# A change to a kernel

A Trainium2 kernel in Tile. Each change is traced through the code before it is run; then its result is given, and at the end why.

## The inputs

The reference program's inputs, by name, type and shape:

~~~text
L0_attn_x: float32 [2, 2048, 256]
L0_attn_lambdas: float32 [6, 1, 1, 256]
L0_attn_k_A: float32 [256, 64]
L0_attn_k_B: float32 [64, 256]
L0_attn_g_A: float32 [256, 128]
L0_attn_g_B: float32 [128, 256]
L0_attn_w_A: float32 [256, 64]
L0_attn_w_B: float32 [64, 256]
L0_attn_w_miu: float32 [1, 1, 256]
L0_attn_a_A: float32 [256, 64]
L0_attn_a_B: float32 [64, 256]
L0_attn_a_time: float32 [1, 1, 256]
L0_attn_x_A: float32 [256, 192]
L0_attn_x_B: float32 [6, 32, 256]
L0_attn_x_miu: float32 [1, 1, 256]
L0_attn_x_time: float32 [4, 64]
L0_attn_gn_gamma: float32 [256]
L0_attn_gn_beta: float32 [256]
L0_attn_rW: float32 [256, 256]
L0_attn_kW: float32 [256, 256]
L0_attn_vW: float32 [256, 256]
L0_attn_oW: float32 [256, 256]
L0_ffn_wi: float32 [1024, 256]
L0_ffn_bi: float32 [1024]
L0_ffn_wo: float32 [256, 1024]
L0_ffn_bo: float32 [256]
L0_ffn_lora_A: float32 [8, 16, 256]
L0_ffn_lora_B: float32 [8, 1024, 16]
L0_ffn_gate_w: float32 [8, 256]
L0_ffn_gate_b: float32 [8]
~~~

## The kernel

This version passes the check below.

~~~python
import heapq
import math
from contextlib import ExitStack
import concourse.bass as bass
import concourse.tile as tile
from concourse import mybir
from concourse.masks import make_identity
from concourse._compat import with_exitstack
F32 = mybir.dt.float32
U8 = mybir.dt.uint8
AF = mybir.ActivationFunctionType
ALU = mybir.AluOpType
AX = mybir.AxisListType
P = 128
B, T, C = 2, 2048, 256
H, HS = 4, 64
DFF, E, R = 1024, 8, 16
L = 64
SUP = 256
NK = SUP // (B * L)
NCH = SUP // L
LEVELS = [1, 2, 4, 8, 16, 32]
LMAX = LEVELS[-1]
LN_EPS = 1e-5
GN_EPS = 1e-5 * H
DW = 66
LOG_TINY = -87.3365
CV = {"lam": 0, "x_miu": 6, "w_miu": 7, "a_time": 8, "x_time": 9}
@with_exitstack
def timemix_gated_by_lora_experts(ctx: ExitStack, tc: tile.TileContext, a: dict, out: bass.AP):
    nc = tc.nc
    PS = bass.MemoryType.PSUM
    const = ctx.enter_context(tc.tile_pool(name="const", bufs=1))
    wp = ctx.enter_context(tc.tile_pool(name="weights", bufs=1))
    hold = ctx.enter_context(tc.tile_pool(name="hold", bufs=1))
    sb2 = ctx.enter_context(tc.tile_pool(name="sb2", bufs=2))
    sb1 = ctx.enter_context(tc.tile_pool(name="sb1", bufs=1))
    ps_f = ctx.enter_context(tc.tile_pool(name="ps_f", bufs=4, space=PS))
    ps_inv = ctx.enter_context(tc.tile_pool(name="ps_inv", bufs=1, space=PS))
    ps_ch = ctx.enter_context(tc.tile_pool(name="ps_ch", bufs=1, space=PS))
    def psf(name):
        return ps_f.tile([P, 512], F32, tag="f", name=name)
    def t512(tag, name, bufs=None):
        return sb2.tile([P, 2, SUP], F32, tag=tag, name=name, bufs=bufs)
    ET = mybir.EngineType
    ctx.enter_context(tc.manual_schedule(engines={ET.PE, ET.DVE, ET.Activation, ET.Pool}))
    matmul = nc.tensor.matmul
    def transpose(out, in_):
        nc.tensor.transpose(out, in_, ident)
    xin = a["x"].rearrange("(b n k p) c -> b n p k c", b=B, k=NK, p=L)
    xout = out.rearrange("b (n k p) c -> b n p k c", k=NK, p=L)
    NBLK = B * T // SUP
    xs_t = {}
    def half(b):
        return slice(L * b, L * b + L)
    def load_x(i):
        if i < NBLK and i not in xs_t:
            t = sb2.tile([P, NK, C], F32, tag="x", name=f"x{i}", bufs=6)
            for b in range(B):
                nc.sync.dma_start(out=t[half(b)], in_=xin[b, i])
            xs_t[i] = t
    load_x(0)
    TURNS = 12
    AT = {
        "stats": 6.6, "root_x": 10.45, "inv_x": 10.49, "xn": 10.7, "xTp": 11.65, "dx": 11.7, "xm": 11.8, "lgp": 0.4,
        "mixp": 0.42, "top": 1.5, "gt": 2.2, "rank": 2.7, "ex": 3.2, "vsum": 3.7, "mix12": 2.3, "mix04": 3.4,
        "mix35": 4.3, "rp": 4.4, "wkp": 5.4, "vp": 6.4, "kp": 7.4, "ssp": 8.4, "dec": 8.7, "ggp": 9.4,
        "root_k": 10.45, "kn": 10.6, "av": 10.9, "rk": 11.9, "bop": 12.5, "eye": -0.2, "query2": 1.7, "key2": 1.72,
        "query4": 3.7, "key4": 3.72, "query8": 5.7, "key8": 5.72, "query16": 7.7, "key16": 7.72, "query32": 9.7,
        "key32": 9.72, "BT0": -0.3, "BT1": 1.4, "ysum": 5.9, "gmean": 6.5, "ysq": 7.8, "gvar": 8.6, "root_y": 10.45,
        "inv_y": 10.5, "scale": 10.8, "gp": 11.8, "ygp": 12.85, "op": 13.6, "la": -0.9, "first": 0.4, "last": 0.95,
    }
    PROFILE = [1, 1, 0.7, 1, 0.7, 1.2, 1.2, 0.8, 1.2, 1.8, 1, 1]
    cvec = const.tile([P, 2, 10], F32, name="cvec")
    nc.sync.dma_start(out=cvec, in_=a["cvec"].rearrange("(m p) j -> p m j", p=P))
    gateb = const.tile([P, E], F32, name="gateb")
    nc.sync.dma_start(out=gateb, in_=a["gate_b"].partition_broadcast(P))
    def weight(name, rows=P):
        src = a[name]
        k, n = src.shape[0] // rows, src.shape[1]
        t = wp.tile([rows, k, n], F32, name=f"w_{name}")
        nc.sync.dma_start(out=t, in_=src.rearrange("(k p) n -> p k n", p=rows))
        return t
    lgT = weight("lgT")
    xA = weight("x_A")
    xB = weight("x_B", 96)
    rWT = weight("rWT")
    lBT = weight("lBT")
    wiT = weight("wiT")
    load_x(1)
    vWT = weight("vWT")
    gA = weight("g_A")
    wkA = weight("wkA")
    aA = weight("a_A")
    aB = wp.tile([P, C], F32, name="w_a_B")
    for b in range(2):
        nc.sync.dma_start(out=aB[half(b)], in_=a["a_B"])
    kWT = weight("kWT")
    wkB = weight("wkB")
    woT = weight("woT")
    gB = weight("g_B")
    oWT = weight("oWT")
    biT = const.tile([P, DFF // P], F32, name="biT")
    nc.sync.dma_start(out=biT, in_=a["bi"].rearrange("(k p) -> p k", p=P), allow_slow_non_contiguous=True)
    gamma = const.tile([P, C], F32, name="gamma")
    nc.sync.dma_start(out=gamma, in_=a["gn_gamma"].partition_broadcast(P))
    beta = const.tile([P, C], F32, name="beta")
    nc.sync.dma_start(out=beta, in_=a["gn_beta"].partition_broadcast(P))
    bo2 = const.tile([P, C], F32, name="bo2")
    nc.sync.dma_start(out=bo2, in_=a["bo"].partition_broadcast(P))
    ident = const.tile([P, P], F32, name="ident")
    make_identity(nc, ident)
    eye = const.tile([P, L], F32, name="eye")
    for b in range(B):
        nc.vector.tensor_copy(eye[half(b)], ident[half(b), half(b)])
    ones = const.tile([P, P], F32, name="ones")
    nc.gpsimd.memset(ones, 1.0)
    lower = const.tile([P, E, E], F32, name="lower")
    nc.gpsimd.memset(lower, 1.0)
    nc.gpsimd.affine_select(out=lower, in_=lower, compare_op=ALU.is_gt, fill=0.0, base=0,
                            pattern=[[1, E], [-1, E]], channel_multiplier=0)
    mask = const.tile([P, len(LEVELS), LMAX], U8, name="mask")
    maskT = const.tile([P, len(LEVELS), LMAX], U8, name="maskT")
    def constants():
        at = -TURNS + 2.96
        yield at
        for t in STbuf:
            nc.gpsimd.memset(t, 0.0)
        for t in Dbuf + M1buf:
            nc.vector.memset(t, 0.0)
            at += 1
            yield at
        nc.vector.tensor_scalar(bo2, bo2, 2.0, None, ALU.mult)
        nc.gpsimd.memset(xtsel, 0.0)
        for c in range(2):
            for par in range(2):
                rows = slice(64 * par, 64 * par + 64)
                nc.vector.tensor_copy(xtsel[rows, c, 2 * c + par : 2 * c + par + 1],
                                      cvec[rows, c, CV["x_time"] : CV["x_time"] + 1])
        for m, second in ((mask, 0), (maskT, 1)):
            mf = hold.tile([P, len(LEVELS) * LMAX], F32, name=f"mf{second}")
            nc.gpsimd.memset(mf, 1.0)
            for li, h in enumerate(LEVELS):
                n, lo = LMAX // h, second * h
                for b in range(B):
                    mv = mf[half(b), li * LMAX : (li + 1) * LMAX].rearrange("p (n h) -> p n h", h=h)
                    nc.gpsimd.affine_select(out=mv, in_=mv, compare_op=ALU.is_ge, fill=0.0, base=-lo,
                                            pattern=[[-2 * h, n], [0, h]], channel_multiplier=1)
                    nc.gpsimd.affine_select(out=mv, in_=mv, compare_op=ALU.is_ge, fill=0.0, base=lo + h - 1,
                                            pattern=[[2 * h, n], [0, h]], channel_multiplier=-1)
                if li % 3 == 2:
                    at += 0.5
                    yield at
            nc.vector.tensor_copy(m, mf.rearrange("p (l c) -> p l c", c=LMAX))
    def mask_of(m, li, h, k):
        n = LMAX // h
        v = m[:, li, :].rearrange("p (n h) -> p n h", h=h)
        return v.unsqueeze(1).broadcast_to([P, k, n, h])
    def runs(ap, h, which):
        d = len(ap.shape)
        if d == 2:
            return ap.rearrange("p (n w h) -> p n w h", w=2, h=h)[:, :, which, :]
        return ap.rearrange("p m (n w h) -> p m n w h", w=2, h=h)[:, :, :, which, :]
    xtsel = const.tile([P, 2, H], F32, name="xtsel")
    def cv(name, c, j=0):
        k = CV[name] + j
        return cvec[:, c, k : k + 1]
    Dbuf = [hold.tile([P, 2, 8 * NK, DW], F32, name=f"D{j}") for j in range(2)]
    M1buf = [hold.tile([P, NK * H, L], F32, name=f"M1_{j}") for j in range(2)]
    STbuf = [hold.tile([P, 2, B, L], F32, name=f"ST_{j}") for j in range(2)]
    first = hold.tile([P, 2, NCH, L], F32, name="first")
    nc.gpsimd.memset(first, 0.0)
    xT_last = [first]
    data = {}
    state = [0]
    count = {"M1": 0}
    def take(bufs, kind):
        count[kind] += 1
        return bufs[count[kind] % len(bufs)]
    TILES = 0.2
    def norm(i):
        base = TURNS * (i - 2)
        yield base
        load_x(i + 1)
        yield base + AT["stats"]
        q = data[i] = {}
        xt = q["x"] = xs_t.pop(i)
        st = sb1.tile([P, NK, 6], F32, tag="bst", name=f"bst{i}")
        mv = sb1.tile([P, NK, 2], F32, tag="bmv", name=f"bmv{i}")
        for k in range(NK):
            nc.vector.bn_stats(st[:, k, :], xt[:, k, :])
        for k in range(NK):
            nc.vector.bn_aggr(mv[:, k, :], st[:, k, :])
        off = sb1.tile([P, NK], F32, tag="off", name=f"off{i}")
        nc.vector.tensor_scalar(off, mv[:, :, 0], -1.0, None, ALU.mult)
        rstd = sb1.tile([P, NK], F32, tag="rstd", name=f"rstd{i}")
        nc.vector.tensor_scalar(rstd, mv[:, :, 1], LN_EPS, None, ALU.add)
        yield base + AT["root_x"]
        nc.scalar.activation(rstd, rstd, AF.Sqrt)
        yield base + AT["inv_x"]
        nc.vector.reciprocal(rstd, rstd)
        nc.gpsimd.tensor_mul(off, off, rstd)
        yield base + AT["xn"]
        xn = sb1.tile([P, NK, C], F32, tag="xn", name=f"xn{i}")
        for k in range(NK):
            nc.scalar.activation(xn[:, k, :], xt[:, k, :], AF.Identity, scale=rstd[:, k : k + 1],
                                 bias=off[:, k : k + 1])
        yield base + AT["xTp"]
        xTp = psf(f"xTp{i}").rearrange("p (c t) -> p c t", c=2)
        for c in range(2):
            for k in range(NK):
                transpose(xTp[:, c, k * P : (k + 1) * P], xn[:, k, c * P : (c + 1) * P])
        xT = q["xT"] = sb2.tile([P, 2, SUP], F32, tag="xT", name=f"xT{i}", bufs=3)
        nc.scalar.copy(xT, xTp)
        yield base + AT["dx"]
        dx = q["dx"] = sb1.tile([P, 2, SUP], F32, tag="dx", name=f"dx{i}")
        xj = xT.rearrange("p c (j t) -> p c j t", t=L)
        dj = dx.rearrange("p c (j t) -> p c j t", t=L)
        xm_, dm = xT.rearrange("p c (j t) -> p (c j) t", t=L), dx.rearrange("p c (j t) -> p (c j) t", t=L)
        nc.gpsimd.tensor_sub(dm[:, :, 1:], xm_[:, :, 0 : L - 1], xm_[:, :, 1:])
        nc.gpsimd.tensor_sub(dj[:, :, B:, 0:1], xj[:, :, 0 : NCH - B, L - 1 : L], xj[:, :, B:, 0:1])
        before = xT_last[0]
        nc.gpsimd.tensor_sub(dj[:, :, 0:B, 0:1], before[:, :, NCH - B :, L - 1 : L], xj[:, :, 0:B, 0:1])
        xT_last[0] = xj
        yield base + AT["xm"]
        xm = q["xm"] = sb1.tile([P, 2, SUP], F32, tag="xm", name=f"xm{i}")
        for c in range(2):
            nc.vector.scalar_tensor_tensor(xm[:, c, :], dx[:, c, :], cv("x_miu", c), xTp[:, c, :],
                                           ALU.mult, ALU.add)
    def front(i):
        base = TURNS * (i - 1)
        yield base + AT["lgp"]
        q = data[i]
        xT, xm, dx = q["xT"], q["xm"], q["dx"]
        lgp = psf(f"lgp{i}")[:, : NK * (P + E)].rearrange("p (k r) -> p k r", k=NK)
        for k in range(NK):
            for c in range(2):
                matmul(lgp[:, k, :], xT[:, c, k * P : (k + 1) * P], lgT[:, c, :], start=(c == 0), stop=(c == 1))
        low = q["low"] = sb2.tile([P, NK, P], F32, tag="low", name=f"low{i}", bufs=3)
        nc.scalar.copy(low, lgp[:, :, 0:P])
        lg = sb1.tile([P, NK, E], F32, tag="lg", name=f"lg{i}")
        nc.vector.tensor_tensor(lg, lgp[:, :, P:], gateb.unsqueeze(1).broadcast_to([P, NK, E]), ALU.add)
        yield base + AT["mixp"]
        mixp = psf(f"mixp{i}").rearrange("p (m t) -> p m t", m=2)
        for m in range(2):
            for c in range(2):
                matmul(mixp[:96, m, :], xA[:, c, m * 96 : (m + 1) * 96], xm[:, c, :],
                       start=(c == 0), stop=(c == 1))
        mix = sb1.tile([96, 2, SUP], F32, tag="mix", name=f"mix{i}")
        nc.scalar.activation(mix, mixp[:96], AF.Tanh)
        q["mix"] = mix
        yield base + AT["top"]
        mx = sb1.tile([P, NK], F32, tag="mx", name=f"mx{i}")
        nc.vector.tensor_reduce(mx, lg, AX.X, ALU.max)
        for k in range(NK):
            nc.vector.tensor_scalar(lg[:, k, :], lg[:, k, :], mx[:, k : k + 1], LOG_TINY,
                                    ALU.subtract, ALU.max)
        ex = sb1.tile([P, NK, E], F32, tag="ex", name=f"ex{i}")
        ey = sb1.tile([P, NK, E], F32, tag="ey", name=f"ey{i}")
        nc.scalar.activation(ex, lg, AF.Sigmoid)
        nc.scalar.activation(ey, lg, AF.Sigmoid, scale=-1.0)
        gt = sb1.tile([P, NK, E, E], F32, tag="gt", name=f"gt{i}")
        eq = sb1.tile([P, NK, E, E], F32, tag="eq", name=f"eq{i}")
        nc.gpsimd.tensor_sub(eq, lg.unsqueeze(2).broadcast_to([P, NK, E, E]), lg.unsqueeze(3).broadcast_to([P, NK, E, E]))
        yield base + AT["gt"]
        nc.vector.tensor_scalar(gt, eq, 0.0, None, ALU.is_gt)
        nc.vector.tensor_scalar(eq, eq, 0.0, None, ALU.is_equal)
        nc.gpsimd.tensor_mul(eq, eq, lower.unsqueeze(1).broadcast_to([P, NK, E, E]))
        nc.gpsimd.tensor_add(gt, gt, eq)
        yield base + AT["rank"]
        rank = sb1.tile([P, NK, E], F32, tag="rank", name=f"rank{i}")
        nc.vector.tensor_reduce(rank, gt, AX.X, ALU.add)
        oh = q["oh"] = sb2.tile([P, NK, 2, E], F32, tag="oh", name=f"oh{i}")
        for s in range(2):
            nc.vector.tensor_scalar(oh[:, :, s, :], rank, float(s), None, ALU.is_equal)
        yield base + AT["ex"]
        nc.vector.reciprocal(ey, ey)
        nc.gpsimd.tensor_mul(ex, ex, ey)
        chosen = sb1.tile([P, NK, E], F32, tag="chosen", name=f"chosen{i}")
        nc.vector.tensor_scalar(chosen, rank, 2.0, None, ALU.is_lt)
        nc.gpsimd.tensor_mul(chosen, chosen, ex)
        yield base + AT["vsum"]
        den = sb1.tile([P, NK], F32, tag="den", name=f"den{i}")
        nc.vector.tensor_reduce(den, ex, AX.X, ALU.add)
        nc.vector.reciprocal(den, den)
        vsum = q["vsum"] = sb2.tile([P, NK], F32, tag="vsum", name=f"vsum{i}", bufs=5)
        nc.vector.tensor_reduce(vsum, chosen, AX.X, ALU.add)
        nc.gpsimd.tensor_mul(vsum, vsum, den)
    def mixes(i):
        base = TURNS * (i - 1)
        yield base + AT["mix12"]
        q = data[i]
        xT, dx = q["xT"], q["dx"]
        mix = q["mix"]
        def mixed(*groups):
            mp = [psf(f"miu{i}_{g}").rearrange("p (c t) -> p c t", c=2) for g in groups]
            for c in range(2):
                for g, p in zip(groups, mp):
                    r0, m = 32 * (g % 3), g // 3
                    matmul(p[:, c, :], xB[r0 : r0 + 32, m, c * P : (c + 1) * P], mix[r0 : r0 + 32, m, :],
                           start=True, stop=True)
            xds = []
            for g, p in zip(groups, mp):
                xd = t512("ta", f"xd{i}_{g}", 6)
                for c in range(2):
                    nc.vector.scalar_tensor_tensor(xd[:, c, :], p[:, c, :], cv("lam", c, g), dx[:, c, :],
                                                   ALU.add, ALU.mult)
                nc.gpsimd.tensor_add(xd, xd, xT)
                xds.append(xd)
            return xds
        def project(w, src, name):
            p = psf(name).rearrange("p (c t) -> p c t", c=2)
            for co in range(2):
                for c in range(2):
                    matmul(p[:, co, :], w[:, c, co * P : (co + 1) * P], src[:, c, :],
                           start=(c == 0), stop=(c == 1))
            return p
        AR = q["AR"] = sb2.tile([P, 2, 516], F32, tag="AR", name=f"AR{i}")
        BK = q["BK"] = sb2.tile([P, 2, 2 * SUP], F32, tag="BK", name=f"BK{i}")
        rv = AR[:, 1, 1:513].rearrange("p (c t) -> p c t", c=2)
        av = AR[:, 0, 0:512].rearrange("p (c t) -> p c t", c=2)
        bv = BK[:, 0, :].rearrange("p (c t) -> p c t", c=2)
        kv = BK[:, 1, :].rearrange("p (c t) -> p c t", c=2)
        xw, xk = mixed(1, 2)
        yield base + AT["mix04"]
        xr, xa = mixed(0, 4)
        yield base + AT["mix35"]
        xv, xg = mixed(3, 5)
        yield base + AT["rp"]
        nc.scalar.copy(rv, project(rWT, xr, f"rp{i}"))
        yield base + AT["wkp"]
        wkp = psf(f"wkp{i}")[:, :SUP]
        for c in range(2):
            for j, src in ((0, xw), (1, xk)):
                matmul(wkp[half(j), :], wkA[:, c, half(j)], src[:, c, :], start=(c == 0), stop=(c == 1))
        wk = sb1.tile([P, SUP], F32, tag="wk", name=f"wk{i}")
        nc.scalar.activation(wk, wkp, AF.Tanh)
        aap = psf(f"aap{i}")[:, :P]
        for c in range(2):
            for j in range(2):
                matmul(aap[half(j), :], aA[:, c, :], xa[:, c, j * P : (j + 1) * P], start=(c == 0), stop=(c == 1))
        aa = sb1.tile([P, P], F32, tag="aa", name=f"aa{i}")
        nc.scalar.copy(aa, aap)
        yield base + AT["vp"]
        vp = psf(f"vp{i}").rearrange("p (k c) -> p k c", k=NK)
        for k in range(NK):
            for c in range(2):
                matmul(vp[:, k, :], xv[:, c, k * P : (k + 1) * P], vWT[:, c, :],
                       start=(c == 0), stop=(c == 1))
        V = q["V"] = sb2.tile([P, NK, C], F32, tag="V", name=f"V{i}")
        nc.scalar.copy(V, vp)
        yield base + AT["kp"]
        kp = ps_ch.tile([P, 2, 512], F32, tag="ch", name=f"kp{i}")
        for co in range(2):
            for c in range(2):
                matmul(kp[:, co, 0:SUP], kWT[:, c, co * P : (co + 1) * P], xk[:, c, :], start=(c == 0), stop=False)
        zp = psf(f"zp{i}").rearrange("p (c t) -> p c t", c=2)
        for co in range(2):
            for dst, j in ((zp[:, co, :], 0), (kp[:, co, 0:SUP], 1)):
                matmul(dst, wkB[half(j), 0, co * P : (co + 1) * P], wk[half(j), :], start=(j == 0), stop=True)
        agp = [psf(f"agp{i}")[:, 0 : 2 * P].rearrange("p (c t) -> p c t", c=2), kp[:, :, SUP : SUP + P]]
        for co in range(2):
            for j in range(2):
                matmul(agp[j][:, co, :], aB[half(j), co * P : (co + 1) * P], aa[half(j), :], start=True, stop=True)
        kp = kp[:, :, 0:SUP]
        ksq = sb1.tile([P, 2, SUP], F32, tag="ksq", name=f"ksq{i}")
        nc.scalar.activation(ksq, kp, AF.Square)
        dec = q["dec"] = sb2.tile([P, 2 * SUP], F32, tag="dec", name=f"dec{i}")
        dec3 = dec.rearrange("p (c t) -> p c t", c=2)
        for co in range(2):
            nc.scalar.activation(dec3[:, co, :], zp[:, co, :], AF.Sigmoid, bias=cv("w_miu", co))
        ag = sb1.tile([P, 2, SUP], F32, tag="ag", name=f"ag{i}")
        for j in range(2):
            for co in range(2):
                nc.scalar.activation(ag[:, co, j * P : (j + 1) * P], agp[j][:, co, :], AF.Sigmoid,
                                     bias=cv("a_time", co))
        kraw = sb1.tile([P, 2, SUP], F32, tag="kraw", name=f"kraw{i}")
        nc.scalar.copy(kraw, kp)
        yield base + AT["ssp"]
        ssp = psf(f"ssp{i}")[:, :SUP]
        for c in range(2):
            matmul(ssp, ones, ksq[:, c, :], start=(c == 0), stop=(c == 1))
        rn = sb1.tile([P, SUP], F32, tag="rn", name=f"rn{i}")
        nc.vector.tensor_scalar(rn, ssp, 1e-24, None, ALU.max)
        nc.vector.reciprocal(rn, rn)
        yield base + AT["dec"]
        nc.vector.tensor_scalar(dec, dec, 2.0**-114, math.exp(-0.5), ALU.max, ALU.mult)
        yield base + AT["ggp"]
        ggp = psf(f"ggp{i}")[:, :SUP]
        for c in range(2):
            matmul(ggp, gA[:, c, :], xg[:, c, :], start=(c == 0), stop=(c == 1))
        gg = q["gg"] = sb2.tile([P, SUP], F32, tag="gg", name=f"gg{i}", bufs=3)
        nc.scalar.activation(gg, ggp, AF.Tanh)
        yield base + AT["root_k"]
        nc.scalar.activation(rn, rn, AF.Sqrt)
        sq = t512("ta", f"sq{i}", 6)
        nc.scalar.activation(sq, dec3, AF.Sqrt)
        yield base + AT["kn"]
        kn = t512("ta", f"kn{i}", 6)
        nc.gpsimd.tensor_mul(kn, kraw, rn.unsqueeze(1).broadcast_to([P, 2, SUP]))
        nc.gpsimd.tensor_mul(kv, kn, sq)
        yield base + AT["av"]
        nc.scalar.mul(av, kn, -1.0)
        nc.vector.scalar_tensor_tensor(bv, ag, 2.0, kn, ALU.mult, ALU.mult)
        yield base + AT["rk"]
        rk = t512("ta", f"rk{i}", 6)
        nc.gpsimd.tensor_mul(rk, kn, rv)
        yield base + AT["bop"]
        bop = psf(f"bop{i}")[:, : NK * H].rearrange("p (k h) -> p k h", h=H)
        for k in range(NK):
            for c in range(2):
                matmul(bop[:, k, :], rk[:, c, k * P : (k + 1) * P], xtsel[:, c, :],
                       start=(c == 0), stop=(c == 1))
        bon = q["bon"] = sb2.tile([P, NK * H], F32, tag="bon", name=f"bon{i}", bufs=3)
        nc.vector.tensor_copy(bon, bop.rearrange("p k h -> p (k h)"))
    def levels(i):
        base = TURNS * i
        yield base + AT["eye"]
        q = data[i]
        AR, BK = q["AR"], q["BK"]
        D = q["D"] = Dbuf[i % 2]
        X = sb1.tile([P, NK * H, L], F32, tag="X", name=f"X{i}")
        Z = q["Z"] = sb2.tile([P, NK * H, L], F32, tag="Z", name=f"Z{i}")
        def blocks():
            for k in range(NK):
                for pair in range(2):
                    for b in range(B):
                        for par in range(2):
                            yield k, pair, b, par, half(par), ((pair * NK + k) * B + b) * L
        def products(li, h):
            levp = [psf(f"lev{i}_{h}_{par}").rearrange("p (m q n h) -> p m q n h", m=4 * NK, q=2, h=h)
                    for par in range(2)]
            for key in range(2):
                for k, pair, b, par, rows, c0 in blocks():
                    matmul(levp[par][half(b), (k * 2 + pair) * 2 + key], BK[rows, key, c0 : c0 + L],
                           runs(AR[rows, :, c0 : c0 + L], h, 1), start=True, stop=True)
            return levp
        def take_products(li, h, levp):
            for par in range(2):
                nc.vector.copy_predicated(
                    runs(D[:, par, :, 0:L], h, 1), mask_of(mask, li, h, 8 * NK),
                    levp[par].rearrange("p m q n h -> p (m q) n h"))
        def last_queries():
            lp = [psf(f"last{i}_{par}")[:, 0 : 4 * NK].unsqueeze(2) for par in range(2)]
            for key in range(2):
                for k, pair, b, par, rows, c0 in blocks():
                    matmul(lp[par][half(b), (k * 2 + pair) * 2 + key, :], BK[rows, key, c0 : c0 + L],
                           AR[rows, 1, c0 + L : c0 + L + 1], start=True, stop=True)
            for par in range(2):
                nc.vector.tensor_copy(
                    D[:, par].rearrange("p (m q) v -> p m q v", q=2)[:, :, 1, L : L + 1], lp[par])
        def decay_on(h):
            np_ = SUP // h
            bpv = q["bp"].rearrange("p (n w) -> p n w", w=2)
            first = bpv[:, :, 0:1].unsqueeze(1).broadcast_to([P, 2, np_, h])
            second = bpv[:, :, 1:2].unsqueeze(1).broadcast_to([P, 2, np_, h])
            if h > 1:
                yield TURNS * i + AT[f"query{h}"]
            qa = runs(AR[:, :, 0 : 2 * SUP], h, 1)
            nc.vector.tensor_tensor(qa, qa, first, ALU.mult)
            if h > 1:
                yield TURNS * i + AT[f"key{h}"]
            ka = runs(BK, h, 0)
            nc.gpsimd.tensor_mul(ka, ka, second)
            nbp = sb2.tile([P, np_], F32, tag=f"bp{2 * h}", name=f"bp{i}_{2 * h}", bufs=3 if h == LMAX else 1)
            nc.gpsimd.tensor_mul(nbp, bpv[:, :, 0], bpv[:, :, 1])
            q["bp"] = nbp
        def each():
            for e in range(H):
                for k in range(NK):
                    for b in range(B):
                        yield e, k, b, k * H + e
        def inv_tile(name):
            t = ps_inv.tile([P, NK, 512], F32, tag="inv", name=name).rearrange("p k (e v) -> p (k e) v", e=H)
            return t[:, :, 0:LMAX], t[:, :, LMAX : LMAX + L]
        def by_run(t, h):
            return t.rearrange("p m (n h) -> p m n h", h=h)
        def first_inverse():
            nt = ps_inv.tile([P, 2, 512], F32, tag="inv", name=f"n{i}")[:, :, 0 : NK * 2 * LMAX]
            nt = nt.rearrange("p z (m n) -> p z m n", n=LMAX)
            for k, pair, b, par, rows, c0 in blocks():
                matmul(nt[half(b), par, k * 2 + pair, :], AR[rows, 0, c0 : c0 + L],
                       runs(BK[rows, 0, c0 : c0 + L], 1, 0).squeeze(2), start=True, stop=True)
            for par in range(2):
                xv = X.rearrange("p (m z) (n w) -> p z m n w", z=2, w=2)[:, par, :, :, 0]
                nc.vector.copy_predicated(xv, maskT[:, 0, :].unsqueeze(1).broadcast_to([P, NK * 2, LMAX]),
                                          nt[:, par])
        def transposed(zt):
            for e, k, b, m in each():
                matmul(zt[half(b ^ k), m], X[half(b), m, :], eye[half(b)], start=True, stop=True)
        def inverse1(li, h, m1):
            m1 = by_run(m1, h)
            for e, k, b, m in each():
                matmul(m1[half(b ^ k), m], D[half(b), e % 2, (k * 2 + e // 2) * 4, 0:L],
                       runs(X[half(b), m, :], h, 0), start=True, stop=True)
        def inverse2(li, h, xp):
            xp, M1 = by_run(xp, h), q["M1"]
            for e, k, b, m in each():
                matmul(xp[half(b), m], Z[half(b ^ k), m, :], runs(M1[half(b ^ k), m, :], h, 0),
                       start=True, stop=True)
        def take_inverse(li, h, xp):
            nc.vector.copy_predicated(runs(X, h, 0), mask_of(maskT, li, h, NK * H), by_run(xp, h))
        def last_inverse(li, h, zp):
            zp, M1 = by_run(zp, h), q["M1"]
            for e, k, b, m in each():
                matmul(zp[half(b), m], M1[half(b), m, :], runs(Z[half(b), m, :], h, 1),
                       start=True, stop=True)
            nc.vector.copy_predicated(runs(Z, h, 1), mask_of(mask, li, h, NK * H), zp)
        q["bp"] = q["dec"]
        nc.gpsimd.tensor_copy(X, eye.unsqueeze(1).broadcast_to([P, NK * H, L]))
        yield base + TILES
        levp = products(0, 1)
        first_inverse()
        yield from decay_on(1)
        take_products(0, 1, levp)
        yield base + 1 + TILES
        levp = products(1, 2)
        zt = inv_tile(f"zt{i}_1")[1]
        transposed(zt)
        nc.scalar.copy(Z, zt)
        take_products(1, 2, levp)
        yield from decay_on(2)
        for li, h in list(enumerate(LEVELS))[1:]:
            yield base + 2 * li + TILES
            m1, zt = inv_tile(f"m1p{i}_{h}")
            inverse1(li, h, m1)
            if h > 2:
                transposed(zt)
            M1 = q["M1"] = take(M1buf, "M1")
            nc.scalar.copy(runs(M1, h, 0), by_run(m1, h))
            if h > 2:
                nc.scalar.copy(Z, zt)
            yield base + 2 * li + 1 + TILES
            if h < LMAX:
                levp = products(li + 1, 2 * h)
                xp = inv_tile(f"x{i}_{h}")[0]
                inverse2(li, h, xp)
                take_inverse(li, h, xp)
                take_products(li + 1, 2 * h, levp)
                yield from decay_on(2 * h)
            else:
                last_queries()
                lastr = AR[:, 1, 1:513].rearrange("p (m t) -> p m t", t=L)[:, :, L - 1 : L]
                last_inverse(li, h, inv_tile(f"z{i}_{h}")[0])
                nc.gpsimd.tensor_tensor(lastr, lastr, q["bp"].unsqueeze(2), ALU.mult)
    def chunks(i):
        base = TURNS * (i + 1)
        yield base - 1 + TILES
        q = data[i]
        AR, BK, V, xt = q["AR"], q["BK"], q["V"], q["x"]
        D, Z = q["D"], q["Z"]
        bpk = q["bp"].rearrange("p (a k b) -> p a k b", a=2, k=NK)
        Y = sb2.tile([P, NK, C], F32, tag="Y", name=f"Y{i}")
        YS = sb1.tile([P, NK, C], F32, tag="YS", name=f"YS{i}")
        BT = [None] * NK
        def of_head(ap, e):
            return ap[:, e * L : (e + 1) * L]
        def pair_matrix(k, b, par, pair, key, query):
            return D[half(b), par, ((k * 2 + pair) * 2 + key) * 2 + query, query : query + L]
        def ch_tile(name):
            return ps_ch.tile([P, 2, 512], F32, tag="ch", name=name)
        def by_pair(ap):
            return ap.rearrange("p z (a j) -> p z a j", a=2)
        def like(ap):
            return ap.rearrange("p (a z j) -> p z a j", a=2, z=2)
        def keys_by_token(k):
            BTp = psf(f"BTp{i}_{k}").rearrange("p (a y s) -> p a y s", a=2, y=2)
            for pair in range(2):
                c0 = (pair * NK + k) * B * L
                for key in range(2):
                    transpose(BTp[:, pair, key, :], BK[:, key, c0 : c0 + P])
            BT[k] = sb2.tile([P, 2, 2, P], F32, tag="BT", name=f"BT{i}_{k}")
            nc.scalar.copy(BT[k], BTp)
        KH = NK * H
        def heads(t):
            return t.rearrange("p k (h j) -> p (k h) j", j=HS)
        def per_head(t):
            return t.unsqueeze(2).broadcast_to([P, KH, HS])
        def bonus():
            bonb = q["bonb"] = sb1.tile([P, NK, C], F32, tag="bonb", name=f"bonb{i}")
            nc.gpsimd.tensor_mul(heads(bonb), heads(V), per_head(q["bon"]))
            nc.gpsimd.tensor_add(bonb, bonb, beta.unsqueeze(1).broadcast_to([P, NK, C]))
        rvp = ch_tile(f"rvp{i}")[:, :, 0:C]
        for k in range(NK):
            for e in range(H):
                for b in range(B):
                    matmul(of_head(rvp[half(b ^ k), k], e), pair_matrix(k, b, e % 2, e // 2, 1, 0),
                           of_head(V[half(b), k, :], e), start=True, stop=True)
        RV = sb1.tile([P, NK, C], F32, tag="RV", name=f"RV{i}")
        nc.scalar.copy(RV, rvp)
        yield base + AT["BT0"]
        keys_by_token(0)
        for k in range(NK):
            yield base + 3 * k + TILES
            S = STbuf[state[0] % 2]
            Sn = STbuf[(state[0] + 1) % 2]
            state[0] += 1
            sa = ch_tile(f"sa{i}_{k}")
            for query, flip in ((0, k), (1, 0)):
                dst = by_pair(sa[:, :, query * P : (query + 1) * P])
                for pair in range(2):
                    for b in range(B):
                        for par in range(2):
                            c0 = ((pair * NK + k) * B + b) * L + query
                            matmul(dst[half(b ^ flip), par, pair, :], AR[half(par), query, c0 : c0 + L],
                                   S[half(par), pair, b, :], start=True, stop=True)
            rhs = sb1.tile([P, C], F32, tag="rhs", name=f"rhs{i}_{k}")
            nc.vector.tensor_tensor(like(rhs), by_pair(sa[:, :, 0:P]), like(RV[:, k, :]), ALU.add)
            nc.scalar.copy(like(YS[:, k, :]), by_pair(sa[:, :, P : 2 * P]))
            yield base + 3 * k + 1 + TILES
            up = ch_tile(f"up{i}_{k}")[:, 0, 0:C]
            for e in range(H):
                for b in range(B):
                    matmul(of_head(up[half(b)], e), Z[half(b ^ k), k * H + e, :], of_head(rhs[half(b ^ k)], e),
                           start=True, stop=True)
            U = sb1.tile([P, C], F32, tag="U", name=f"U{i}_{k}")
            nc.scalar.copy(U, up)
            if k == 0:
                yield base + AT["BT1"]
                keys_by_token(1)
                bonus()
            yield base + 3 * k + 2 + TILES
            uv = ch_tile(f"uv{i}_{k}")
            sp = by_pair(uv[:, :, 0:P])
            for pair in range(2):
                for key, val in ((1, V[:, k, :]), (0, U)):
                    for par in range(2):
                        for b in range(B):
                            matmul(sp[half(par), b, pair, :], BT[k][half(b), pair, key, half(par)],
                                   of_head(val[half(b)], 2 * pair + par), start=(key == 1), stop=(key == 0))
            yp = uv[:, :, P : P + C]
            for e in range(H):
                for key, val in ((1, V[:, k, :]), (0, U)):
                    for b in range(B):
                        matmul(of_head(yp[half(b), b], e), pair_matrix(k, b, e % 2, e // 2, key, 1),
                               of_head(val[half(b)], e), start=(key == 1), stop=(key == 0))
            for pair in range(2):
                for b in range(B):
                    nc.vector.scalar_tensor_tensor(Sn[:, pair, b, :], S[:, pair, b, :], bpk[:, pair, k, b : b + 1],
                                                   sp[:, b, pair, :], ALU.mult, ALU.add)
            for b in range(B):
                nc.scalar.copy(Y[half(b), k, :], yp[half(b), b])
        yield base + AT["ysum"]
        nc.gpsimd.tensor_add(Y, Y, YS)
        yield base + AT["gmean"]
        gmean = sb1.tile([P, KH], F32, tag="gmean", name=f"gmean{i}")
        nc.vector.tensor_reduce(gmean, heads(Y), AX.X, ALU.add)
        nc.vector.scalar_tensor_tensor(heads(Y), per_head(gmean), -1.0 / HS, heads(Y), ALU.mult, ALU.add)
        yield base + AT["ysq"]
        ysq = t512("tc", f"ysq{i}")
        nc.scalar.activation(ysq, Y, AF.Square)
        yield base + AT["gvar"]
        gvar = sb1.tile([P, KH], F32, tag="gvar", name=f"gvar{i}")
        nc.vector.tensor_reduce(gvar, heads(ysq), AX.X, ALU.add)
        nc.vector.tensor_scalar(gvar, gvar, 1.0 / HS, GN_EPS, ALU.mult, ALU.add)
        yield base + AT["root_y"]
        nc.scalar.activation(gvar, gvar, AF.Sqrt)
        yield base + AT["inv_y"]
        nc.vector.reciprocal(gvar, gvar)
        for k in range(NK):
            for e in range(H):
                y = of_head(Y[:, k, :], e)
                nc.scalar.mul(y, y, gvar[:, k * H + e : k * H + e + 1])
        yield base + AT["scale"]
        nc.gpsimd.tensor_mul(Y, Y, gamma.unsqueeze(1).broadcast_to([P, NK, C]))
        nc.gpsimd.tensor_add(Y, Y, q["bonb"])
        yield base + AT["gp"]
        gp = psf(f"gp{i}").rearrange("p (k c) -> p k c", k=NK)
        for k in range(NK):
            matmul(gp[:, k, :], q["gg"][:, k * P : (k + 1) * P], gB[:, 0, :], start=True, stop=True)
        nc.vector.tensor_tensor(Y, Y, gp, ALU.mult)
        yield base + AT["ygp"]
        ygp = psf(f"ygp{i}").rearrange("p (c t) -> p c t", c=2)
        for c in range(2):
            for k in range(NK):
                transpose(ygp[:, c, k * P : (k + 1) * P], Y[:, k, c * P : (c + 1) * P])
        yg = t512("tc", f"yg{i}")
        nc.scalar.copy(yg, ygp)
        yield base + AT["op"]
        op = psf(f"op{i}").rearrange("p (k c) -> p k c", k=NK)
        for k in range(NK):
            for c in range(2):
                matmul(op[:, k, :], yg[:, c, k * P : (k + 1) * P], oWT[:, c, :],
                       start=(c == 0), stop=(c == 1))
        gate = q["gate"]
        for k in range(NK):
            nc.vector.scalar_tensor_tensor(gate[:, k, :], op[:, k, :], q["vsum"][:, k : k + 1], gate[:, k, :],
                                           ALU.mult, ALU.mult)
        nc.gpsimd.tensor_add(xt, xt, gate)
        for b in range(B):
            nc.sync.dma_start(out=xout[b, i], in_=xt[half(b)])
        del data[i]
    def experts(i):
        parts = experts_at(i)
        yield next(parts)
        q = data[i]
        xT, oh, vsum = q["xT"], q["oh"], q["vsum"]
        la = t512("tf", f"la{i}").rearrange("p k (s r) -> p k s r", s=2)
        for s in range(2):
            nc.gpsimd.tensor_tensor(
                la[:, :, s, :].rearrange("p k (e r) -> p k e r", r=R),
                q["low"].rearrange("p k (e r) -> p k e r", r=R),
                oh[:, :, s, :].unsqueeze(3).broadcast_to([P, NK, E, R]), ALU.mult)
        yield next(parts)
        latp = psf(f"latp{i}").rearrange("p (s t) -> p s t", s=2)
        for s in range(2):
            for k in range(NK):
                transpose(latp[:, s, k * P : (k + 1) * P], la[:, k, s, :])
        lat = t512("tf", f"lat{i}")
        nc.scalar.copy(lat, latp)
        hT = sb1.tile([P, DFF // P, SUP], F32, tag="hT", name=f"hT{i}")
        for f in range(DFF // P):
            yield next(parts)
            fc = slice(f * P, (f + 1) * P)
            basep = psf(f"basep{i}_{f}")[:, :SUP]
            for c in range(2):
                matmul(basep, wiT[:, c, fc], xT[:, c, :], start=(c == 0), stop=(c == 1))
            bs = sb2.tile([P, SUP], F32, tag="base", name=f"base{i}_{f}")
            nc.scalar.activation(bs, basep, AF.Identity, bias=biT[:, f : f + 1])
            yield next(parts)
            lop = psf(f"lop{i}_{f}").rearrange("p (s t) -> p s t", s=2)
            matmul(lop, lBT[:, 0, fc], lat, start=True, stop=True)
            hs = sb2.tile([P, 2, SUP], F32, tag="hs", name=f"hs{i}_{f}")
            nc.vector.tensor_tensor(hs, lop, bs.unsqueeze(1).broadcast_to([P, 2, SUP]), ALU.add)
            nc.scalar.activation(hs, hs, AF.Relu)
            nc.gpsimd.tensor_add(hT[:, f, :], hs[:, 0, :], hs[:, 1, :])
        gate = q["gate"] = t512("gate", f"gate{i}", 3)
        for k in range(NK):
            fop = None
            for fs in range(0, DFF // P, 4):
                yield next(parts)
                fop = fop if fs else psf(f"fop{i}_{k}")[:, :C]
                for f in range(fs, fs + 4):
                    matmul(fop, hT[:, f, k * P : (k + 1) * P], woT[:, f, :],
                           start=(f == 0), stop=(f == DFF // P - 1))
            nc.vector.tensor_tensor(gate[:, k, :], fop, bo2, ALU.add)
        yield next(parts)
        sg = t512("tf", f"sg{i}")
        for k in range(NK):
            nc.scalar.activation(sg[:, k, :], gate[:, k, :], AF.Sigmoid, scale=vsum[:, k : k + 1])
        nc.gpsimd.tensor_mul(gate, gate, sg)
    COSTS = [0, 256] + [512, 512] * (DFF // P) + [1024] * 4 + [0]
    SHARES = [0.8] + [0.914] * (NBLK - 1) + [0.9, 0.6]
    def experts_at(i):
        done = 0
        for n, cost in enumerate(COSTS):
            p, w = i + done / sum(COSTS), -1
            while w < NBLK and p >= SHARES[w + 1]:
                p -= SHARES[w + 1]
                w += 1
            p *= sum(PROFILE) / SHARES[w + 1]
            j = 0
            while j < TURNS - 1 and p >= PROFILE[j]:
                p -= PROFILE[j]
                j += 1
            at = TURNS * w + j + AT["first"] + (AT["last"] - AT["first"]) * min(p / PROFILE[j], 1.0)
            at = max(at, TURNS * (i - 1) + 5.0)
            yield at if n else at + AT["la"]
            done += cost
    parts = [constants()]
    for i in range(NBLK):
        parts += [norm(i), front(i), mixes(i), levels(i), chunks(i), experts(i)]
    queue = [(next(g), n) for n, g in enumerate(parts)]
    heapq.heapify(queue)
    while queue:
        at, n = queue[0]
        after = next(parts[n], None)
        if after is None:
            heapq.heappop(queue)
        else:
            assert after >= at, (n, at, after)
            heapq.heapreplace(queue, (after, n))
def kernel(**inputs):
    import numpy as np
    import concourse.bacc as bacc
    from concourse.bass_utils import run_bass_kernel_spmd
    g = {k[3:]: np.asarray(v) for k, v in inputs.items()}
    at = {k[5:]: v for k, v in g.items() if k.startswith("attn_")}
    ff = {k[4:]: v for k, v in g.items() if k.startswith("ffn_")}
    flat = {
        "x": at["x"].reshape(B * T, C),
        "cvec": np.stack([*at["lambdas"].reshape(6, C), at["x_miu"].reshape(C), at["w_miu"].reshape(C),
                          at["a_time"].reshape(C), at["x_time"].reshape(C)], axis=1),
        "x_A": at["x_A"],
        "x_B": at["x_B"].reshape(192, C),
        "rWT": at["rW"].T, "kWT": at["kW"].T, "vWT": at["vW"].T, "oWT": at["oW"].T,
        "wkA": np.concatenate([at["w_A"], at["k_A"]], axis=1),
        "wkB": np.concatenate([at["w_B"], at["k_B"]], axis=0),
        "a_A": at["a_A"], "a_B": at["a_B"], "g_A": at["g_A"], "g_B": at["g_B"],
        "gn_gamma": at["gn_gamma"], "gn_beta": at["gn_beta"],
        "lgT": np.concatenate([ff["lora_A"].reshape(E * R, C), ff["gate_w"]], axis=0).T, "gate_b": ff["gate_b"],
        "lBT": ff["lora_B"].transpose(0, 2, 1).reshape(E * R, DFF),
        "wiT": ff["wi"].T, "bi": ff["bi"], "woT": ff["wo"].T, "bo": ff["bo"],
    }
    nc = bacc.Bacc("TRN2", target_bir_lowering=False, num_devices=1)
    arrays, args = {}, {}
    for name, v in flat.items():
        v = np.ascontiguousarray(v)
        arrays[f"in_{name}"] = v
        args[name] = nc.dram_tensor(f"in_{name}", v.shape, mybir.dt.from_np(v.dtype), kind="ExternalInput").ap()
    out = nc.dram_tensor("out_0", (B, T, C), F32, kind="ExternalOutput").ap()
    with tile.TileContext(nc) as tc:
        timemix_gated_by_lora_experts(tc, args, out)
    r = run_bass_kernel_spmd(nc, [arrays], core_ids=[0])
    return r.results[0]["out_0"]
~~~

## The check

Each version is built for the chip and then run in the instruction-level simulator with its race detector on. The run must end, and the outputs must be finite and agree with the reference within bounds. A version can fail by a data race, a semaphore race, a deadlock, NaN or inf, wrong values, a read of memory that it has not written, or a refusal by the build. The simulator fills memory that was never written with NaN and refuses most reads of bytes that still belong to an earlier tile. Tile gives a tile its slot at its first write; tiles of one tag take their slots in the order in which the code first writes them, while other ready work may be reordered; a deadlock over slots is found when the kernel is built. The race detector takes semaphore waits and drains, with what follows from them, as order. Queue order serves between TensorE's matmuls and transposes, except in the row-tile case below; on another engine it does not order a compute instruction's write after an earlier compute instruction's read, whatever the distance. It also counts as data races, when nothing orders them, two engines on one PSUM bank and 32-partition quadrant, reads included; two matmuls from different row tiles of one tiling mode into one bank and quadrant; and two Pool instructions in which different Q7 cores both read or both write the same 16 partitions, the cores being counted from each operand's start partition. A wait on an engine's compute instruction covers its earlier compute instructions. Most reads of SBUF or PSUM bytes last written under another tensor's name are refused, padding included.

## Change 1, to the kernel above

~~~diff
--- before.py
+++ after.py
@@ -286,6 +286,16 @@
         vsum = q["vsum"] = sb2.tile([P, NK], F32, tag="vsum", name=f"vsum{i}", bufs=5)
         nc.vector.tensor_reduce(vsum, chosen, AX.X, ALU.add)
         nc.gpsimd.tensor_mul(vsum, vsum, den)
+    def bonus_sums(i):
+        q = data[i]
+        bop = psf(f"bop{i}")[:, : NK * H].rearrange("p (k h) -> p k h", h=H)
+        for k in range(NK):
+            for c in range(2):
+                for j in range(2):
+                    matmul(bop[half(j), k, :], q["rk"][:, c, k * P + j * L : k * P + (j + 1) * L], xtsel[:, c, :],
+                           start=(c == 0), stop=(c == 1))
+        bon = q["bon"] = sb2.tile([P, NK * H], F32, tag="bon", name=f"bon{i}", bufs=3)
+        nc.vector.tensor_copy(bon, bop.rearrange("p k h -> p (k h)"))
     def mixes(i):
         base = TURNS * (i - 1)
         yield base + AT["mix12"]
@@ -341,6 +351,8 @@
                 matmul(aap[half(j), :], aA[:, c, :], xa[:, c, j * P : (j + 1) * P], start=(c == 0), stop=(c == 1))
         aa = sb1.tile([P, P], F32, tag="aa", name=f"aa{i}")
         nc.scalar.copy(aa, aap)
+        if i:
+            bonus_sums(i - 1)
         yield base + AT["vp"]
         vp = psf(f"vp{i}").rearrange("p (k c) -> p k c", k=NK)
         for k in range(NK):
@@ -403,16 +415,12 @@
         nc.scalar.mul(av, kn, -1.0)
         nc.vector.scalar_tensor_tensor(bv, ag, 2.0, kn, ALU.mult, ALU.mult)
         yield base + AT["rk"]
-        rk = t512("ta", f"rk{i}", 6)
+        rk = sb1.tile([P, 2, SUP], F32, tag="rk", name=f"rk{i}")
         nc.gpsimd.tensor_mul(rk, kn, rv)
-        yield base + AT["bop"]
-        bop = psf(f"bop{i}")[:, : NK * H].rearrange("p (k h) -> p k h", h=H)
-        for k in range(NK):
-            for c in range(2):
-                matmul(bop[:, k, :], rk[:, c, k * P : (k + 1) * P], xtsel[:, c, :],
-                       start=(c == 0), stop=(c == 1))
-        bon = q["bon"] = sb2.tile([P, NK * H], F32, tag="bon", name=f"bon{i}", bufs=3)
-        nc.vector.tensor_copy(bon, bop.rearrange("p k h -> p (k h)"))
+        q["rk"] = rk
+        if i == NBLK - 1:
+            yield base + AT["bop"]
+            bonus_sums(i)
     def levels(i):
         base = TURNS * i
         yield base + AT["eye"]
@@ -500,12 +508,19 @@
                        start=True, stop=True)
         def take_inverse(li, h, xp):
             nc.vector.copy_predicated(runs(X, h, 0), mask_of(maskT, li, h, NK * H), by_run(xp, h))
-        def last_inverse(li, h, zp):
-            zp, M1 = by_run(zp, h), q["M1"]
-            for e, k, b, m in each():
-                matmul(zp[half(b), m], M1[half(b), m, :], runs(Z[half(b), m, :], h, 1),
-                       start=True, stop=True)
-            nc.vector.copy_predicated(runs(Z, h, 1), mask_of(mask, li, h, NK * H), zp)
+        def last_inverse(h, zp):
+            M1 = q["M1"]
+            for par in range(2):
+                for k in range(NK):
+                    for pair, b in ((0, 0), (1, 1), (0, 1), (1, 0)):
+                        m = k * H + 2 * pair + par
+                        matmul(zp[half(b ^ pair), pair, k, par, :], M1[half(b), m, :], Z[half(b), m, h : 2 * h],
+                               start=True, stop=True)
+            Zv = Z.rearrange("p (k a z) v -> p k a z v", k=NK, a=2)
+            for b in range(B):
+                for pair in range(2):
+                    c = b ^ pair
+                    nc.vector.tensor_copy(Zv[L * b : L * b + h, :, pair, :, h : 2 * h], zp[L * c : L * c + h, pair])
         q["bp"] = q["dec"]
         nc.gpsimd.tensor_copy(X, eye.unsqueeze(1).broadcast_to([P, NK * H, L]))
         yield base + TILES
@@ -541,7 +556,8 @@
             else:
                 last_queries()
                 lastr = AR[:, 1, 1:513].rearrange("p (m t) -> p m t", t=L)[:, :, L - 1 : L]
-                last_inverse(li, h, inv_tile(f"z{i}_{h}")[0])
+                zp = ps_inv.tile([P, 2, 512], F32, tag="inv", name=f"z{i}_{h}")[:, :, 0 : NK * 2 * h]
+                last_inverse(h, zp.rearrange("p a (k z v) -> p a k z v", k=NK, z=2))
                 nc.gpsimd.tensor_tensor(lastr, lastr, q["bp"].unsqueeze(2), ALU.mult)
     def chunks(i):
         base = TURNS * (i + 1)
@@ -581,8 +597,8 @@
             nc.gpsimd.tensor_mul(heads(bonb), heads(V), per_head(q["bon"]))
             nc.gpsimd.tensor_add(bonb, bonb, beta.unsqueeze(1).broadcast_to([P, NK, C]))
         rvp = ch_tile(f"rvp{i}")[:, :, 0:C]
-        for k in range(NK):
-            for e in range(H):
+        for e in range(H):
+            for k in range(NK):
                 for b in range(B):
                     matmul(of_head(rvp[half(b ^ k), k], e), pair_matrix(k, b, e % 2, e // 2, 1, 0),
                            of_head(V[half(b), k, :], e), start=True, stop=True)
@@ -608,13 +624,17 @@
             nc.vector.tensor_tensor(like(rhs), by_pair(sa[:, :, 0:P]), like(RV[:, k, :]), ALU.add)
             nc.scalar.copy(like(YS[:, k, :]), by_pair(sa[:, :, P : 2 * P]))
             yield base + 3 * k + 1 + TILES
-            up = ch_tile(f"up{i}_{k}")[:, 0, 0:C]
-            for e in range(H):
-                for b in range(B):
-                    matmul(of_head(up[half(b)], e), Z[half(b ^ k), k * H + e, :], of_head(rhs[half(b ^ k)], e),
-                           start=True, stop=True)
+            up = ch_tile(f"up{i}_{k}")[:, :, 0:P]
+            for par in range(2):
+                for pair in range(2):
+                    for b in range(B):
+                        e = 2 * pair + par
+                        matmul(up[half(b ^ pair), pair, par * L : (par + 1) * L], Z[half(b ^ k), k * H + e, :],
+                               of_head(rhs[half(b ^ k)], e), start=True, stop=True)
             U = sb1.tile([P, C], F32, tag="U", name=f"U{i}_{k}")
-            nc.scalar.copy(U, up)
+            nc.scalar.copy(U[:, 0:P], up[:, 0, :])
+            for b in range(B):
+                nc.scalar.copy(U[half(b), P:C], up[half(1 - b), 1, :])
             if k == 0:
                 yield base + AT["BT1"]
                 keys_by_token(1)
@@ -628,18 +648,21 @@
                         for b in range(B):
                             matmul(sp[half(par), b, pair, :], BT[k][half(b), pair, key, half(par)],
                                    of_head(val[half(b)], 2 * pair + par), start=(key == 1), stop=(key == 0))
-            yp = uv[:, :, P : P + C]
-            for e in range(H):
+            yp = uv[:, :, P : 2 * P]
+            for par in range(2):
                 for key, val in ((1, V[:, k, :]), (0, U)):
-                    for b in range(B):
-                        matmul(of_head(yp[half(b), b], e), pair_matrix(k, b, e % 2, e // 2, key, 1),
-                               of_head(val[half(b)], e), start=(key == 1), stop=(key == 0))
+                    for pair, b in ((0, 0), (1, 1), (0, 1), (1, 0)):
+                        e = 2 * pair + par
+                        matmul(yp[half(b ^ pair), pair, par * L : (par + 1) * L],
+                               pair_matrix(k, b, par, pair, key, 1), of_head(val[half(b)], e),
+                               start=(key == 1), stop=(key == 0))
             for pair in range(2):
                 for b in range(B):
                     nc.vector.scalar_tensor_tensor(Sn[:, pair, b, :], S[:, pair, b, :], bpk[:, pair, k, b : b + 1],
                                                    sp[:, b, pair, :], ALU.mult, ALU.add)
+            nc.scalar.copy(Y[:, k, 0:P], yp[:, 0, :])
             for b in range(B):
-                nc.scalar.copy(Y[half(b), k, :], yp[half(b), b])
+                nc.scalar.copy(Y[half(b), k, P:C], yp[half(1 - b), 1, :])
         yield base + AT["ysum"]
         nc.gpsimd.tensor_add(Y, Y, YS)
         yield base + AT["gmean"]
~~~

### Trace

1. The hunks, in order.
- `bonus_sums`: new helper; `bop` (tag "f") is written in halves `half(j)` from `q["rk"]`; `bon` (bufs=3) moves with it.
- `mixes`: `bonus_sums(i - 1)` is called after the `aa` copy.
- `rk` leaves tag "ta" for its own `sb1` tag; only the last block keeps the "bop" step.
- `last_inverse`: new `zp` layout [P, pair, k, par, 32], outputs at `half(b ^ pair)`, four `tensor_copy` in place of one `copy_predicated`.
- The caller builds that view on tag "inv".
- `rvp`: loops `e` and `k` swapped.
- `up`: two banks, bank = pair; three copies into `U`.
- `yp`: columns 128:256 of `uv`, bank = pair; three copies into `Y`.

2. Is `data[i-1]["rk"]` alive and `bon` ready? `rk(i-1)` is written at 12(i-2)+11.9 = 12i-12.1. `bonus_sums(i-1)` runs at 12(i-1)+5.4 = 12i-6.6. `del data[i-1]` comes at 12i+13.6. `bonus()` of block i-1 reads `bon` at 12i+1.4, after the write. `rk(i)` takes the single slot at 12i-0.1, after the reader at 12i-6.6. For i=1: write at -0.1, read at 5.4, next write at 11.9. For i=7 (NBLK = 8): `bonus_sums(6)` at 77.4, `rk7` at 83.9, `bonus_sums(7)` at 84.5. No slot cycle forms. The new tag costs 2 KiB per partition; the total is not formed here.

3. `xtsel` is filled in `constants` at about -5.04, before the first read at 5.4. In `bop`, groups j=0 and j=1 lie on partitions 0-63 and 64-127, different quadrants; order is k, c, j, so k=0 stops before k=1 starts. Contraction covers all 128 rows, so there is no row tiling. Token k·128 + j·64 + t lands on partition 64j + t, as before.

4. `last_inverse` values. With h=32, `runs(Z, 32, 1)` was columns 32:64, equal to `Z[half(b), m, h : 2 * h]`. The mask for li=5, second=0: n=1, lo=0, keeps p ≥ 0 and 31 - p ≥ 0 within each half, so rows 0..31. The copies take rows `L*c : L*c+32` into `L*b : L*b+32`, the same set. `m = k*H + 2*pair + par` matches "(k a z)" with a=pair, z=par. Z half b, pair 1 was produced at `half(b ^ 1)` and is read from c = b^1. The values agree; the partition shift 0↔64 starts on quadrant boundaries.

5. `last_inverse` row tiles. The operands `M1[half(b)]` and `Z[half(b)]` make the row tile b. Outputs, as (bank, half): (0,0) → bank 0, half 0, row 0; (1,1) → bank 1, half 0, row 1; (0,1) → bank 0, half 1, row 1; (1,0) → bank 1, half 1, row 0. Each bank × half has one row tile within this tile. All entries read by the copies are written.

6. `rvp`: bank k, half b^k, row tile b; the mapping is unchanged, and every matmul is start and stop. The swap alters order only.

7. `up`, k=0: row tile b^0 = b, output bank pair, half b^pair: (0,h0) row 0, (0,h1) row 1, (1,h1) row 0, (1,h0) row 1. For k=1 the rows flip but stay one per bank × half. `U[:, 0:P]` takes heads 0,1 from bank 0; `U[half(b), P:C]` takes heads 2,3 from `up[half(1-b), 1]`, where b^1 = 1-b put them. All three readers are ScalarE.

8. `yp` flags. For par=0: four starts (key 1) on four distinct bank × half, then four stops; par=1 follows. The `sp` groups finish earlier in TensorE order, and the Trainium skill, "PSUM — Partial Sum Buffer", states that a start clears the written bits and leaves the data. `sp` data at columns 0:128 survives, and `yp` sits at 128:256. The `Y` copies mirror step 7.

9. `yp` row tiles against `sp` in the same tile `uv`. `sp[half(par), b, pair, :]` is bank b, partitions `half(par)` for par 0 and 1, with operands `BT[k][half(b), ...]` and `val[half(b)]`. So bank 0 receives row tile 0 on all four quadrants and bank 1 receives row tile 1 on all four. The old `yp[half(b), b]` was bank b with row tile b, which agreed. The new `yp[half(b ^ pair), pair, ...]` uses `pair_matrix(k, b, ...)` = `D[half(b), ...]`, row tile b:
- (0,0): bank 0, partitions 0-63, row 0; agrees with `sp`.
- (1,1): bank 1, partitions 0-63, row 1; agrees.
- (0,1): bank 0, partitions 64-127, row 1; `sp` wrote there from row 0.
- (1,0): bank 1, partitions 64-127, row 0; `sp` wrote there from row 1.
Both sets have K=64 and M=64 (`half(par)` columns of `BT`; `query : query + L` columns of `D`), so the tiling mode is the same.

10. Does anything order them? The last `sp` matmuls (pair 1, key 0, par 1) write bank 0 and bank 1, partitions 64-127. The third and fourth `yp` matmuls follow two instructions later. They read `D` and `V`, both produced long before, and `uv` already has its slot from the first `sp` write. A wait on `U` precedes the `sp` key-0 matmuls themselves and so does not cover their completion. The readers of `sp` (`scalar_tensor_tensor`) and the `Y` copies are written after all `yp` matmuls, so no other engine stands between. The columns differ (0:128 against 128:256), and Tile gives two TensorE instructions queue order only. The same skill page says that different row tiles cannot access one bank together and that software must synchronise them. The check counts two such matmuls into one bank and quadrant as a race. It is met in `chunks(0)`, k=0, at turn 12+2.2.

11. The remaining place: VectorE reads `sp` and ScalarE reads `yp` in the same banks of `uv`. Tile serialises two engines on one bank within a tensor. Across tiles of tag "ch" or "inv", the slot passes through release waits on readers that waited for TensorE.

12. Weighing. Slots, indices and accumulation flags close in steps 2 to 8, and the arithmetic is preserved. The one fault is in steps 9 and 10: `yp` for (pair, b) = (0,1) and (1,0) writes bank × quadrant regions that `sp` wrote from the other row tile, with queue order alone between them. This holds on every schedule, since the TensorE order is fixed by the code. The forecast is a data race on the `uv` PSUM banks in the first chunk of block 0.

Verdict before the run: it fails with a data race (chance of passing: 10 in 100).

### Result

The version failed with a data race.

~~~text
PsumBankConflict: PSUM bank conflict (core 0): PE WRITE(uv0_0_1691) and the earlier PE WRITE(uv0_0_1691) both use PSUM bank 6, partitions 64-95, and nothing orders them: the earlier instruction is PE instruction #855 and engine PE is only synchronized with PE instructions through #784. PSUM collision: two Tensor Engine matmuls from different row tiles (stationary operands at SBUF partitions 0 and 64, tiling mode 64x64) write the same PSUM bank quadrant (partitions 64-127 and 64-127) without ordering. The PE array runs different row tiles of one tiling mode concurrently; on trn2 this is NRT error 1004 (PSUM_COLLISION) at 4 or more fp32 columns per matmul and silently wrong sums at 1-2 columns.
Prior Instruction I-1706 :  PE Matmult out=[dt.float32@uv0_0_1691_set+65600:[[1024, 64], [1, 64]]] in=[dt.float32@U0_0_1603_set+192:[[256, 64], [1, 64]], dt.float32@BT0_0_1477_set+320:[[512, 64], [1, 64]]] start_tensor_calc=False stop_tensor_calc=True tile_size=(64, 64) tile_position=(0, 64) 
Current Instruction I-1710 :  PE Matmult out=[dt.float32@uv0_0_1691_set+65664:[[1024, 64], [1, 64]]] in=[dt.float32@V0_371_set+32768:[[512, 64], [1, 64]], dt.float32@D0_148_set+135367:[[2112, 64], [1, 64]]] start_tensor_calc=True stop_tensor_calc=False tile_size=(64, 64) tile_position=(64, 64) 
~~~

## Trying a fix

Step 9 found it: I-1706 is `sp` (pair 1, key 0, par 1, b 0), row 0; I-1710 is `yp` (0,1), row 64, both in bank 6, partitions 64-127. Writing `sp` into bank `b ^ par` gives every bank and half one row tile and keeps the new `yp` layout.

~~~diff
--- before.py
+++ after.py
@@ -647,5 +647,5 @@
                     for par in range(2):
                         for b in range(B):
-                            matmul(sp[half(par), b, pair, :], BT[k][half(b), pair, key, half(par)],
+                            matmul(sp[half(par), b ^ par, pair, :], BT[k][half(b), pair, key, half(par)],
                                    of_head(val[half(b)], 2 * pair + par), start=(key == 1), stop=(key == 0))
             yp = uv[:, :, P : 2 * P]
@@ -659,6 +659,9 @@
             for pair in range(2):
                 for b in range(B):
-                    nc.vector.scalar_tensor_tensor(Sn[:, pair, b, :], S[:, pair, b, :], bpk[:, pair, k, b : b + 1],
-                                                   sp[:, b, pair, :], ALU.mult, ALU.add)
+                    for par in range(2):
+                        rows = half(par)
+                        nc.vector.scalar_tensor_tensor(Sn[rows, pair, b, :], S[rows, pair, b, :],
+                                                       bpk[rows, pair, k, b : b + 1],
+                                                       sp[rows, b ^ par, pair, :], ALU.mult, ALU.add)
             nc.scalar.copy(Y[:, k, 0:P], yp[:, 0, :])
             for b in range(B):
~~~

For `sp` and `yp` alike, the row tile now equals bank XOR half, for both values of k. Each pair still opens four disjoint groups and closes them before the next pair. The state update becomes eight half-height instructions instead of four, with all SBUF operands starting together and no new storage. A fault in a later chunk, hidden by the first message, is the remaining risk; steps 2 to 8 show none. Chance of passing: 90 in 100.

The patched version passed the check.

The passing run confirms that the chosen banks leave no clash in `uv` and that no later fault was hidden. It does not cover a chip, on which the patched version was not run. The patch cures the fault without adding a wait, and keeps every part of the change. It gives up the four full-height `Sn` updates for each k, which become eight over half the partitions. The code shows no other place to mend.

## Why change 1 failed

The rule comes from the message and from the Trainium skill, "PSUM — Partial Sum Buffer": different row tiles of one tiling mode may not write one bank and quadrant without synchronisation, whatever the columns. Before the change, `sp` and `yp[half(b), b]` both kept the bank equal to the row tile. A chip could be harmed too: that page gives error 1004 at four or more fp32 columns, and these matmuls write 64 (not run on a chip).

The trace in hindsight. The forecast before the run was right. Steps 9 and 10 decided it. One count in step 10 is false: "follow two instructions later". The third `yp` matmul is three after the last `sp` matmul, and four after the bank 0 write it collides with (I-1706 to I-1710). Step 2 is false in "NBLK = 8": `NBLK = B * T // SUP` is 2·2048/256 = 16. The last block is therefore i=15, with `bonus_sums(14)` at 173.4, `rk15` at 179.9 and `bonus_sums(15)` at 180.5, while `bonus_sums(7)` runs at 89.4, not 84.5. The order of reader and next write is the same, so the step's conclusion stands. Step 5 labels its pairs "(bank, half)", but they are (pair, b); the banks, halves and rows that it gives after the arrows are right. The second clash, (1,0) on bank 1, was not reported, since the check stopped first; the patched version does not have it, as `sp` there writes bank 1, partitions 64-127 from row tile 0 as well. The SBUF total left unformed in step 2 is settled, since the build succeeded, and the patched version keeps the code cleared in steps 2 to 7.

To carry over. When a change alters the PSUM bank, the quadrant or the row tile of a matmul that contracts over fewer than 128 rows, list bank, quadrant and operand start partition for every matmul into that tile, the untouched groups included. Two row tiles of one tiling mode on one bank and quadrant need more order between them than the TensorE queue gives, such as a wait, even at disjoint columns.
